# A change to a kernel

A Trainium2 kernel in raw Bass. Each change is traced through the code before it is run; then its result is given, and at the end why.

## The kernel

This version passes the check below. Parts that the changes do not touch are left out, as marked.

~~~python
from collections import namedtuple
from contextlib import ExitStack, contextmanager
import concourse.bass as bass
from concourse import mybir
F32 = mybir.dt.float32
I32 = mybir.dt.int32
U32 = mybir.dt.uint32
BF16 = mybir.dt.bfloat16
ACT = mybir.ActivationFunctionType
ALU = mybir.AluOpType
AX = mybir.AxisListType
N, D, E, ED = 3125, 256, 100000, 64
P = 128
NT = -(-N // P)
NP = NT * P
KB = D // P
SUBS = 2
# ... lines 18 to 20 left out
NI = 416
# ... lines 22 to 24 left out
WS = 16
WI = WS // SUBS
NW = NS // WS
PAD_DST = NP - 1
H, DH = 8, 32
# ... lines 30 to 33 left out
VW = DH + 1
KV = D + H * VW
# ... lines 36 to 39 left out
def hold(eng, sem, value, ticks):
    eng.wait_ge(sem, value)
    eng.sem_inc(ticks, 1)
# ... lines 43 to 54 left out
    sh.semaphores = 0
def stage_copy_edges(nc, sh, x, dst, src, ew):
    R, W = 125, E // 125
    with ExitStack() as ctx:
        def sb(name, shape, dt=F32):
            return ctx.enter_context(nc.sbuf_tensor(name, shape, dt))
        def sem(name):
            return ctx.enter_context(semaphore(nc, sh, name))
# ... lines 63 to 65 left out
        after = sb("after", [R, W], I32)
# ... lines 67 to 122 left out
def stage_sort(nc, sh, ef):
    J = EP // P
    BANKS = [(c, min(512, NP - c)) for c in range(0, NP, 512)]
    with ExitStack() as ctx:
        def sb(n, shape, dt=F32):
            return ctx.enter_context(nc.sbuf_tensor(f"sort_{n}", shape, dt))
        def sem(n):
            return ctx.enter_context(semaphore(nc, sh, f"sort_{n}"))
# ... lines 131 to 140 left out
        to = sb("to", [P, 1], I32)
# ... lines 142 to 145 left out
        bank = ctx.enter_context(nc.psum_tensor("sort_bank", [P, 7, 512], F32))
        turned = ctx.enter_context(nc.psum_tensor("sort_turned", [P, 512], F32))
        loaded = sem("loaded")
        made = sem("made")
# ... lines 150 to 163 left out
        with nc.Block() as block:
            @block.sync
            def _(sp):
                with sp.If(sp.value_load(sh.unsorted[0:1, 0:1], min_val=0, max_val=P) != 0):
# ... lines 168 to 170 left out
                    sp.sem_inc(column_out, 16)
                    with sp.Fori(0, J) as j:
# ... lines 173 to 176 left out
                        sp.dma_start(sh.ef_p[:, bass.ds(j * P, P)], column[:, :]).then_inc(column_out, 16)
                    sp.wait_ge(column_out, 16 * J + 16)
            @block.gpsimd
            def _(pool):
                with pool.If(pool.value_load(sh.unsorted[0:1, 0:1], min_val=0, max_val=P) != 0):
                    pool.iota(arrays[3][:, :], pattern=[[1, J]], base=0, channel_multiplier=J).then_inc(made, 1)
                    pool.iota(node_i[:, :], pattern=[[1, NP]], base=0, channel_multiplier=0).then_inc(made, 1)
                    pool.affine_select(out=earlier[:, :], in_=sh.ones[:, :], compare_op=ALU.is_gt, fill=0.0,
                                       base=0, pattern=[[1, P]], channel_multiplier=-1).then_inc(made, 1)
# ... lines 186 to 198 left out
            def _(pe):
                with pe.If(pe.value_load(sh.unsorted[0:1, 0:1], min_val=0, max_val=P) != 0):
# ... lines 201 to 204 left out
                    pe.wait_ge(made, 3)
# ... lines 206 to 211 left out
                    with pe.Fori(0, J) as j:
                        hold(pe, row_in, 16 * j + 16, pe_ticks)
                        pe.transpose(turned[0:ED, 0:P], row[:, :], sh.ident[:, :]).then_inc(turn_ready, 1)
            @block.vector
            def _(dve):
                with dve.If(dve.value_load(sh.unsorted[0:1, 0:1], min_val=0, max_val=P) != 0):
                    dve.memset(start[:, :], 0.0)
                    dve.wait_ge(loaded, 48)
                    dve.wait_ge(made, 3)
# ... lines 221 to 227 left out
                    dve.sem_inc(here_ready, 1)
# ... lines 229 to 236 left out
                    with dve.Fori(0, J) as j:
                        dve.tensor_scalar(here[:, :], node[:, :], dst_f[:, bass.ds(j, 1)], None, ALU.is_equal)
                        dve.drain()
                        dve.sem_inc(here_ready, 1)
# ... lines 241 to 243 left out
                        dve.sem_inc(here_ready, 1)
# ... lines 245 to 250 left out
                    dve.sem_inc(sent_out, 4)
                    with dve.Fori(0, J) as j:
# ... lines 253 to 257 left out
                        dve.sem_inc(send_ready, 1)
                    with dve.Fori(0, J) as j:
# ... lines 260 to 262 left out
                        dve.sem_inc(order_ready, 1)
# ... lines 264 to 266 left out
                        dve.sem_inc(column_ready, 1)
def stage_edge_tables(nc, sh):
    with ExitStack() as ctx:
        def sb(name, shape, dt=F32):
            return ctx.enter_context(nc.sbuf_tensor(name, shape, dt))
        def sem(name):
            return ctx.enter_context(semaphore(nc, sh, name))
# ... lines 274 to 281 left out
        tiles = sb("tiles", [P, 2, NCH])
        count = sb("count", [P, NCH])
        through = sb("through", [P, NCH])
        before = sb("before", [P, NCH])
# ... lines 286 to 308 left out
        bank = ctx.enter_context(nc.psum_tensor("bank", [P, 3, 512], F32))
        wide, turned = bank[:, 0:2, :], bank
# ... lines 311 to 322 left out
        ids_in = sem("ids_in")
# ... lines 324 to 330 left out
        with nc.Block() as block:
            @block.sync
            def _(sp):
                with nc.allow_non_contiguous_dma(reason="two words of each chunk"):
                    d = sh.dst_p.rearrange("(a c e) -> a c e", a=1, e=EC)
                    sp.dma_start(ends[:, 0, :], d[:, :, 0]).then_inc(ends_in, 16)
                    sp.dma_start(ends[:, 1, :], d[:, :, EC - 1]).then_inc(ends_in, 16)
                    sp.wait_ge(chunks_ready, 1)
# ... lines 339 to 345 stand in the diff
                    sp.dma_start(sh.xn_d[g * TU * P:(g + 1) * TU * P, :].rearrange("(t p) f -> p t f", p=P),
                                 sh.xn[:, g * TU:(g + 1) * TU, :]).then_inc(stored, 16)
                sp.wait_ge(goal_ready, 1)
                sp.dma_start(sh.goal_d.rearrange("(b p) e -> p b e", b=NBK), goal[0:HB, :, :]).then_inc(ids_in, 16)
                sp.wait_ge(key_ready, 1)
                sp.dma_start(sh.key_d.rearrange("(b p) e -> p b e", b=NBK), key[0:HB, :, :]).then_inc(ids_in, 16)
                sp.wait_ge(ids_in, 64)
                sp.wait_ge(stored, 16 * TG)
            @block.gpsimd
            def _(pool):
# ... lines 356 to 359 left out
                for b in range(NBK):
                    for to, of in ((dst_r[0:HB, b, :], sh.dst_p), (src_r[0:HB, b, :], sh.src_p),
                                   (rows[0:HB, 2, b, :], sh.ew_p)):
                        pool.indirect_dma_start(to, None, of.rearrange("(c e) -> c e", e=EC),
# ... lines 364 to 366 left out
            def _(pe):
# ... lines 368 to 371 left out
                for t in range(NT):
# ... lines 373 to 375 left out
                    for k in range(KB):
                        last = pe.transpose(norm_turned[:, t % TU, k * P:(k + 1) * P], sh.xn[:, t, k * P:(k + 1) * P],
                                            sh.ident[:, :])
                    last.then_inc(norm_turn_ready, 1)
                pe.wait_ge(rows_ready, 1)
                for a in range(3):
                    for b in range(NBK):
# ... lines 383 to 385 left out
                        for k in range(SUBS):
# ... lines 387 to 401 left out
            def _(dve):
# ... lines 403 to 479 left out
                for a, to in enumerate((sh.lane_of, sh.src_of, sh.weight_of)):
                    for n in range(2):
                        dve.wait_ge(turned_ready, 2 * a + n + 1)
                        dve.tensor_copy(to[:, n * 2 * HB * SUBS:(n + 1) * 2 * HB * SUBS]
                                        .rearrange("p (b i k) -> p b k i", b=2, k=SUBS),
                                        turned[:, (2 * a + n) % 3, 0:2 * HB * SUBS]
                                        .rearrange("p (b k i) -> p b k i", b=2, k=SUBS)).then_inc(turned_kept, 1)
def stage_norm(nc, sh, name, load=None, table=None, turn=True, source=None, to=None, gain=None, shift=None,
               table_stored=None):
    with ExitStack() as ctx:
        def sb(n, shape, dt=F32):
            return ctx.enter_context(nc.sbuf_tensor(f"{name}_{n}", shape, dt))
        def sem(n):
            return ctx.enter_context(semaphore(nc, sh, f"{name}_{n}"))
# ... lines 494 to 498 left out
        turned = ctx.enter_context(nc.psum_tensor(f"{name}_turned", [P, TU, 512], F32))
# ... lines 500 to 508 left out
        with nc.Block() as block:
            @block.sync
            def _(sp):
# ... lines 512 to 519 left out
                if table is not None:
                    for g in range(TG):
                        sp.wait_ge(rows_ready, TU * (g + 1))
                        sp.dma_start(table[g * TU * P:(g + 1) * TU * P, :].rearrange("(t p) f -> p t f", p=P),
                                     to[:, g * TU:(g + 1) * TU, :]).then_inc(table_stored, 16)
            @block.vector
            def _(dve):
# ... lines 527 to 529 left out
                if source is None:
                    dve.sem_inc(rows_ready, NT)
# ... lines 532 to 548 left out
            def _(act):
# ... lines 550 to 552 left out
                if turn:
                    if gain is not None:
                        act.wait_ge(affine_in, 32)
                    act.sem_inc(turn_used, TU)
                    with act.Fori(0, TG) as g:
                        for u in range(TU):
                            hold(act, turn_ready, TU * g + (u + 1), act_ticks)
                            if gain is None:
                                act.activation(sh.xt[:, :, bass.ds((TU * g + u) * P, P)],
                                               turned[:, u, 0:KB * P].rearrange("p (k n) -> p k n", k=KB),
                                               ACT.Copy).then_inc(turn_used, 1)
# ... lines 564 to 578 left out
def stage_aggregate(nc, sh, ef_t, we, be, wk, wv, wq_t, w_out, b_out, eps_w, gnn0_loads):
    HD = P
    UI = 2 * WI
    NB = UI * SUBS
# ... lines 583 to 585 left out
    W = D + 1
    WE = WS * P // 2
    BIG = 1.0e30
    with ExitStack() as ctx:
        def sb(n, shape, dt=F32):
            return ctx.enter_context(nc.sbuf_tensor(f"agg_{n}", shape, dt))
        def sem(n):
            return ctx.enter_context(semaphore(nc, sh, f"agg_{n}"))
        rows = sb("rows", [P, NB, W])
        member = sb("member", [P, NB // 2, P])
# ... lines 596 to 623 left out
        sums = ctx.enter_context(nc.psum_tensor("agg_sums", [P, 4, 512], F32))
# ... lines 625 to 632 left out
        added = sem("added")
# ... lines 634 to 664 left out
        with nc.Block() as block:
            @block.sync
            def _(sp):
# ... lines 668 to 671 left out
                def feats_load(n, p):
                    with sp.If(unsorted == 0):
                        sp.dma_start(feats[0:ED, p, :], ef_t[:, bass.ds(n * WE, WE)]).then_inc(feats_in[p], 16)
                    with sp.If(unsorted != 0):
                        sp.dma_start(feats[0:ED, p, :], sh.ef_p[:, bass.ds(n * WE, WE)]).then_inc(feats_in[p], 16)
# ... lines 677 to 683 left out
                for to, of in gnn0_loads:
                    sp.dma_start(to, of).then_inc(sh.gnn0_in, 16)
# ... lines 686 to 696 left out
                def ep_store(n, p):
                    sp.wait_ge(ep_ready, 2 * n + 2)
                    sp.dma_start(sh.ep_d[bass.ds(n * WI, WI)].rearrange("c p f -> p c f"),
                                 ep[:, p, :].rearrange("p (c f) -> p c f", c=WI)).then_inc(ep_out[p], 16)
# ... lines 701 to 727 left out
            def _(act):
# ... lines 729 to 744 left out
                act.sem_inc(ep_out[0], 16)
                act.sem_inc(ep_out[1], 16)
                items(0, KEYS_AT)
                for g, (c, w) in enumerate(COLS):
                    act.wait_ge(keys_ready, g + 1)
                    act.activation(kt[:, c:c + w], keys[:, g % 2, 0:w], ACT.Copy).then_inc(keys_kept, 1)
# ... lines 751 to 754 left out
                for t in range(NT):
# ... lines 756 to 758 left out
                    act.activation(ke[:, t % 2, :], turned[:, t % 2, 0:P], ACT.Copy).then_inc(turn_kept, 1)
# ... lines 760 to 770 left out
            def _(dve):
# ... lines 772 to 775 left out
                def add_sums(b):
                    _, tiles = nc.values_load_multi_w_load_instructions(
                        sh.tile_id[0:1, BI * b:BI * (b + 1)], engines=(mybir.EngineType.DVE,), min_val=0, max_val=NT - 1)
                    for n, t in enumerate(tiles):
                        dve.wait_ge(summed, WI + BI * b + n + 1)
                        a = sh.acc_rows[:, bass.ds(t, 1), 0:W].rearrange("p a w -> p (a w)")
                        dve.tensor_tensor(a, a, sums[:, n, 0:W], ALU.add).then_inc(added, 1)
# ... lines 783 to 801 left out
                dve.sem_inc(added, 4)
# ... lines 803 to 863 left out
            def _(pe):
# ... lines 865 to 873 left out
                def sum_items(b):
                    for j in range(BI * b, BI * (b + 1)):
                        pe.wait_ge(added, j + 1)
# ... lines 877 to 887 left out
                pe.sem_inc(summed, WI)
# ... lines 889 to 901 left out
                pe.wait_ge(added, 4 + UI * ZSUM_AT)
                def turn(t):
                    if t >= 2:
                        pe.wait_ge(turn_kept, t - 1)
                    pe.transpose(turned[:, t % 2, 0:P], kt[:, t * P:(t + 1) * P], sh.ident[:, :]).then_inc(turn_ready, 1)
# ... lines 907 to 943 left out
def stage_gnn0(nc, sh):
    NG = len(COLS)
    with ExitStack() as ctx:
        def sb(n, shape, dt=F32):
            return ctx.enter_context(nc.sbuf_tensor(f"gnn0_{n}", shape, dt))
        def ps(n, shape, dt=F32):
            return ctx.enter_context(nc.psum_tensor(f"gnn0_{n}", shape, dt))
        def sem(n):
            return ctx.enter_context(semaphore(nc, sh, f"gnn0_{n}"))
# ... lines 953 to 967 left out
        bank = ps("bank", [P, 4, 512])
# ... lines 969 to 1118 left out
FB = F1 // P
GT = 4
# ... lines 1121 to 1124 left out
        def sb(n, shape, dt=F32):
            return ctx.enter_context(nc.sbuf_tensor(f"gate_{n}", shape, dt))
        def sem(n):
            return ctx.enter_context(semaphore(nc, sh, f"gate_{n}"))
# ... lines 1129 to 1189 left out
GS = 256
EX = 8
# ... lines 1192 to 1195 left out
def stage_moe(nc, sh, w1_of, w2_of, b1_of, b2_of, function):
    A = GS // P
    with ExitStack() as ctx:
        def sb(n, shape, dt=F32):
            return ctx.enter_context(nc.sbuf_tensor(f"moe_{n}", shape, dt))
        def ps(n, shape, dt=F32):
            return ctx.enter_context(nc.psum_tensor(f"moe_{n}", shape, dt))
        def sem(n):
            return ctx.enter_context(semaphore(nc, sh, f"moe_{n}"))
        earlier = sb("earlier", [P, P])
        chosen = sb("chosen", [P, NT, EX])
        through = sb("through", [P, EX, NT])
        total = sb("total", [P, EX])
        before = sb("before", [P, EX])
# ... lines 1210 to 1213 left out
        at = sb("at", [P, NT, EX])
# ... lines 1215 to 1242 left out
        hidden = sb("hidden", [P, FB, GS])
# ... lines 1244 to 1247 left out
        bank, inverse = turned[:, 0], turned[:, 1]
        made = sem("made")
# ... lines 1250 to 1267 left out
        with nc.Block() as block:
# ... lines 1269 to 1281 left out
            def _(pool):
                pool.affine_select(out=earlier[:, :], in_=sh.ones[:, :], compare_op=ALU.is_gt, fill=0.0,
                                   base=0, pattern=[[1, P]], channel_multiplier=-1).then_inc(made, 1)
                pool.iota(pair_i[:, :, :], pattern=[[2 * P, NT], [1, 2]], base=1, channel_multiplier=2).then_inc(made, 1)
                pool.iota(spare_i[:, :], pattern=[[P, HI]], base=SPARE + 1, channel_multiplier=1).then_inc(made, 1)
# ... lines 1287 to 1308 left out
            def _(pe):
# ... lines 1310 to 1333 left out
                pe.wait_ge(made, 1)
                pe.wait_ge(total_ready, 1)
                pe.matmul(bank[:, 0:EX], earlier[:, :], total[:, :], start=True, stop=True)
                pe.matmul(bank[:, EX:2 * EX], sh.ones[:, :], total[:, :], start=True, stop=True).then_inc(summed, 1)
# ... lines 1338 to 1344 left out
                pe.sem_inc(turn_ready, 2)
                pe.sem_inc(down_ready, 2)
# ... lines 1347 to 1361 left out
            def _(act):
                def keep(q):
                    act.activation(cols[:, q, :, :].rearrange("p k n -> p (k n)"), turned[:, q, :], ACT.Copy
                                   ).then_inc(cols_ready, 1)
# ... lines 1366 to 1372 left out
                act.sem_inc(cols_ready, 1)
# ... lines 1374 to 1386 left out
            def _(dve):
# ... lines 1388 to 1394 left out
                dve.wait_ge(made, 3)
# ... lines 1396 to 1457 left out
                dve.sem_inc(y_ready, 2)
                dve.sem_inc(y_free, 2)
# ... lines 1460 to 1466 left out
def stage_ffg(nc, sh, w1_of, w2_of, b1_of, mix_gain):
    with ExitStack() as ctx:
        def sb(n, shape, dt=F32):
            return ctx.enter_context(nc.sbuf_tensor(f"ffg_{n}", shape, dt))
        def sem(n):
            return ctx.enter_context(semaphore(nc, sh, f"ffg_{n}"))
# ... lines 1473 to 1476 left out
        hidden = sb("hidden", [P, FB, GT * P])
# ... lines 1478 to 1499 left out
        with nc.Block() as block:
# ... lines 1501 to 1540 left out
            def _(act):
# ... lines 1542 to 1545 left out
                def keep(g):
                    act.wait_ge(turn_ready, g + 1)
                    c = g * GT * P
                    w = min(GROUPS[g][1] * P, N - c)
                    for k in range(KB):
                        last = act.activation(sh.xt[:, k, c:c + w], up[:, k, 0:w], ACT.Copy,
                                              accum_out=sh.col_sums[:, k, g:g + 1])
                        if w < GROUPS[g][1] * P:
                            last = act.activation(sh.xt[:, k, c + w:NP], up[:, k, w:NP - c], ACT.Copy)
                    last.then_inc(turn_kept, 1)
# ... lines 1556 to 1625 left out
def stage_ffx(nc, sh, w1_of, w2_of, b1_of, gamma, beta, out):
    with ExitStack() as ctx:
        def sb(n, shape, dt=F32):
            return ctx.enter_context(nc.sbuf_tensor(f"ffx_{n}", shape, dt))
        def sem(n):
            return ctx.enter_context(semaphore(nc, sh, f"ffx_{n}"))
# ... lines 1632 to 1635 left out
        hidden = sb("hidden", [P, FB, GT * P])
# ... lines 1637 to 1652 left out
        added = sem("added")
        stored = sem("stored")
        with nc.Block() as block:
            @block.sync
            def _(sp):
# ... lines 1658 to 1663 left out
                for g, tiles in GROUPS:
                    sp.wait_ge(added, g + 1)
# ... lines 1666 to 1718 left out
            def _(dve):
# ... lines 1720 to 1726 left out
                def finish(g):
# ... lines 1728 to 1740 left out
                    dve.tensor_tensor(sh.x[:, a, :], sh.x[:, a, :], sh.work[:, a, :], ALU.add).then_inc(added, 1)
# ... lines 1742 to 1767 left out
def stage_mid(nc, sh, w, bq, bk, bv, g5, s5, wk, wq, wv, wo, mbq, mbk, mbv, bo, g3, s3, gain3, shift3, b2):
    NG = len(COLS)
    NB = NG * KB
    YB, RB, TB, KVB, PB = 10, 8, 4, 4, 3
    LEAD = 2
    with ExitStack() as ctx:
        def sb(n, shape, dt=F32):
            return ctx.enter_context(nc.sbuf_tensor(f"mid_{n}", shape, dt))
        def ps(n, shape, dt=F32):
            return ctx.enter_context(nc.psum_tensor(f"mid_{n}", shape, dt))
        def sem(n):
            return ctx.enter_context(semaphore(nc, sh, f"mid_{n}"))
# ... lines 1780 to 1809 left out
        values = kv[:, :, D:KV].rearrange("p q (h v) -> p q h v", h=H)
# ... lines 1811 to 1817 left out
        bank = out[:, :, :, :].rearrange("p a b c -> p (a b) c")
# ... lines 1819 to 1869 left out
        with nc.Block() as block:
# ... lines 1871 to 1908 left out
            def _(pe):
# ... lines 1910 to 1920 left out
                def collect(t):
                    pe.wait_ge(phi_k_ready, t + 1)
                    rows = min(P, N - t * P)
                    for k in range(KB):
                        pe.matmul(zsum[:, k, 0:D], kr[0:rows, t % PB, k * P:(k + 1) * P], sh.xn[0:rows, t, :],
                                  start=(t == 0), stop=False, skip_group_check=True)
                        last = pe.matmul(zsum[:, k, D:D + 1], kr[0:rows, t % PB, k * P:(k + 1) * P], sh.ones[0:rows, 0:1],
                                         start=False, stop=(t == NT - 1), skip_group_check=True)
                    last.then_inc(zsummed, 1)
# ... lines 1930 to 2363 left out
def stage_flash(nc, sh, w1, w2, b1):
    G = WS // 4
    W = H * VW
    LO, HI_ = slice(0, D), slice(D, KV)
    BIG = 1.0e30
    with ExitStack() as ctx:
        def sb(n, shape, dt=F32):
            return ctx.enter_context(nc.sbuf_tensor(f"flash_{n}", shape, dt))
        def ps(n, shape, dt=F32):
            return ctx.enter_context(nc.psum_tensor(f"flash_{n}", shape, dt))
        def sem(n):
            return ctx.enter_context(semaphore(nc, sh, f"flash_{n}"))
        ring = sh.store[:, 0:2 * WS * KV].rearrange("p (s c) -> p s c", c=KV)
# ... lines 2377 to 2380 left out
        hidden = sb("hidden", [P, FB, P])
        goal = sb("goal", [P, 2, WS * P], BF16)
        mem_t = sb("mem_t", [P, 2, 512])
        member = sb("member", [P, 2, 4, P])
# ... lines 2385 to 2394 left out
        own_i = sb("own_i", [P, WS], I32)
        row_j = sb("row_j", [P, 1])
        row_i = sb("row_i", [P, 2], I32)
# ... lines 2398 to 2403 left out
        back = sb("back", [H, WS + 1])
        carry = sb("carry", [H, 2, WS])
        fall = sb("fall", [H, 1])
# ... lines 2407 to 2412 stand in the diff
        up = ps("up", [P, 512])
        down = ps("down", [P, 512])
        st, ends, carried, pt = small[:, 0:P], small[0:H, P:P + 2 * WS], small[:, 160:160 + 2 * WS], small[:, 192:192 + P + H]
# ... lines 2416 to 2443 left out
        sums_done = sem("sums_done")
        rescaled = sem("rescaled")
        added = sem("added")
        up_ready = sem("up_ready")
# ... lines 2448 to 2458 stand in the diff
            body(Window(0, 0, 1), None, None)
            for i in range(0, NT):
                body(Window(2 * i + 1, 1, i + 1), Window(2 * i, 0, i + 1), (i, 0))
# ... lines 2462 to 2464 left out
        with nc.Block() as block:
            @block.sync
            def _(sp):
# ... lines 2468 to 2471 left out
                def load(w, p, first=False):
                    if not first:
                        sp.wait_ge(off_ready, G * w - G)
                    sp.dma_start(goal[:, p, :], sh.goal_d[bass.ds(WI * w, WI), :].rearrange("(a i) e -> a (i e)", a=1)
# ... lines 2476 to 2478 left out
                    for n in range(WI):
                        c = sp.value_load(sh.chunk_id[0:1, bass.ds(WI * w + n, 1)], min_val=0, max_val=NCH - 1)
                        sp.dma_start(ep[:, p, n * SUBS:(n + 1) * SUBS, :].rearrange("p k d -> p (k d)"),
                                     sh.ep_d[bass.ds(c, 1)].rearrange("c p f -> p (c f)")).then_inc(ep_in[p], 16)
                    if not first:
                        sp.wait_ge(p_ready, w - 1)
                    lines = sh.flags_d[bass.ds(WS * w, WS)].rearrange("j n e -> j (n e)")
# ... lines 2486 to 2488 left out
                    sp.dma_start(steps[:, p, :], sh.steps_d[bass.ds(w, 1), :].to_broadcast([H, 4 * WS + 1])
# ... lines 2490 to 2493 left out
                for i in range(1, NT):
# ... lines 2495 to 2497 left out
                    sp.dma_start(xt_s[:, :, :], sh.xt_d[bass.ds(i, 1)].rearrange("t p k n -> p (t k) n")).then_inc(xt_in, 16)
                load(NW - 2, 0)
                load(NW - 1, 1)
                sp.wait_ge(sums_done, 2 * WI + WI * (NW - 1))
                sp.dma_start(sh.x[:, :, :], sh.x_d).then_inc(sh.x_back, 16)
                sp.wait_ge(sums_done, 2 * WI + WI * NW)
                sp.dma_start(sh.xn[:, :, :], sh.xn2_d).then_inc(sh.xn_back, 16)
            @block.gpsimd
            def _(pool):
                pool.iota(own_i[:, :], pattern=[[1, WS]], base=0, channel_multiplier=0).then_inc(iotas, 1)
                pool.iota(row_i[:, 0:1], pattern=[[1, 1]], base=0, channel_multiplier=1).then_inc(iotas, 1)
                def gather(w, p):
                    for g in range(G):
                        hold(pool, sums_done, WI * w + (2 * g + 2), pool_ticks)
                        for k in range(4):
                            s = p * WS + 4 * g + k
                            c = WS * w + 4 * g + k
                            pool.indirect_dma_start(ring[:, s, :], None, sh.kv_d,
# ... lines 2516 to 2521 left out
            def _(pe):
                pe.sem_inc(sums_done, 2 * WI)
                pe.sem_inc(down_ready, 1)
                pe.wait_ge(heads_ready, 1)
                pe.transpose(small[0:H, 0:P], row_head[:, :], sh.ident[:, :]).then_inc(heads_ready, 1)
                pe.wait_ge(heads_kept, 1)
                def ask(s, g, tiles):
                    pe.wait_ge(mem_t_ready, G * s.at + (g + 1))
                    if not (isinstance(s.at, int) and s.at == 0 and g == 0):
                        pe.wait_ge(mult_done, G * s.at + g)
                    for n in range(2):
                        t = tiles[2 * g + n]
                        for k in range(SUBS):
                            c = n * SUBS + k
# ... lines 2536 to 2557 stand in the diff
                        pe.wait_ge(exp_ready, a.at + 1)
                        pe.transpose(st, scaled[:, :], sh.ident[:, :]).then_inc(st_ready, 1)
                    if ffn is not None:
                        i, half = ffn
# ... lines 2562 to 2570 left out
                    if s is not None:
                        ask_tiles = tile_numbers(pe, s)
                    if a is not None:
                        pe.wait_ge(z_ready, a.at + 1)
# ... lines 2575 to 2578 left out
                    if a is not None:
                        pe.wait_ge(chain_ready, a.at + 1)
                        pe.matmul(carried, head_row[:, :], carry[:, :, :].rearrange("h a j -> h (a j)"),
                                  start=True, stop=True).then_inc(carry_ready, 1)
                    if ffn is not None:
                        pe.wait_ge(hidden_ready, 2 * i + (half + 2))
                        pe.wait_ge(down_added, i + 1)
                        for m in range(FB):
                            last = pe.matmul(down[:, 0:D], hidden[:, m, :], w2_s[:, half * FB + m, :],
                                             start=(half == 0 and m == 0), stop=(half == 1 and m == FB - 1))
                        last.then_inc(down_ready, 1)
                    if a is not None:
                        pe.wait_ge(p_ready, a.at + 1)
                        pe.transpose(pt[:, 0:P], low[:, :], sh.ident[:, :])
                        pe.matmul(pt[:, P:P + H], first_hot[:, :], diag[:, :], start=True, stop=True).then_inc(back_ready, 1)
# ... lines 2594 to 2622 stand in the diff
                act.sem_inc(hidden_ready, 1)
                act.sem_inc(exp_ready, 1)
                act.wait_ge(heads_ready, 2)
                act.activation(head_row[:, :], small[0:H, 0:P], ACT.Copy).then_inc(heads_kept, 1)
                def place(s, g):
                    n = G * s.at + g
                    if g == 0:
                        act.wait_ge(goal_in[s.side], 16 * s.turn)
                    if not (isinstance(n, int) and n < 2):
                        act.wait_ge(query_ready, n - 1)
                    act.activation(mem_t[:, g % 2, :], goal[:, s.side, g * 512:(g + 1) * 512], ACT.Abs,
# ... lines 2634 to 2637 left out
                def belong(a, g):
                    hold(act, sums_done, WI * a.at + (2 * g + 2 * WI - 2), act_ticks)
                    for k in range(4):
                        act.activation(member[:, g % 2, k, :], sh.lane[:, :], ACT.Abs, scale=-1.0,
                                       bias=sh.lane_of[:, bass.ds(WS * a.at + (4 * g + k), 1)])
                    act.drain()
# ... lines 2644 to 2653 stand in the diff
                        place(s, 0)
                    if s is not None:
                        place(s, 1)
                    if ffn is not None:
# ... lines 2658 to 2660 left out
                        act.wait_ge(down_ready, 2 * i + (half + 1))
                        for m in range(FB):
                            last = act.activation(hidden[:, m, :], up[:, m * P:(m + 1) * P], ACT.Relu,
                                                  bias=b1_s[:, half * FB + m:half * FB + m + 1])
# ... lines 2665 to 2697 stand in the diff
                dve.wait_ge(iotas, 2)
                dve.tensor_scalar(row_i[:, 1:2], row_i[:, 0:1], WS - 1, None, ALU.bitwise_and)
                dve.tensor_scalar(row_i[:, 0:1], row_i[:, 0:1], WS.bit_length() - 1, None, ALU.arith_shift_right)
# ... lines 2701 to 2704 left out
                dve.drain()
                dve.tensor_scalar(bar[:, :], own[:, :], row_j[:, 0:1], -4.0 * BIG, ALU.not_equal, ALU.mult)
                dve.tensor_scalar(row_head[:, :], own[:, 0:H], sides[:, 0:1], None, ALU.is_equal)
# ... lines 2708 to 2713 stand in the diff
                    dve.wait_ge(gathered[s.side][g], 64 * s.turn)
                    if g == 0:
                        dve.wait_ge(ep_in[s.side], 16 * WI * s.turn)
                    r = key_rows(s, g).rearrange("p k (h d) -> p k h d", h=H)
                    dve.tensor_tensor(r, r, ep[:, s.side, 4 * g:4 * g + 4, :].unsqueeze(2).to_broadcast([P, 4, H, DH]), ALU.add
                                      ).then_inc(add_done, 1)
                def mult(s, g):
                    dve.wait_ge(add_done, G * s.at + (g + 1))
                    dve.wait_ge(query_ready, G * s.at + (g + 1))
                    r = key_rows(s, g)
                    dve.tensor_tensor(r, r, query[:, :].rearrange("p (k f) -> p k f", k=4), ALU.mult).then_inc(mult_done, 1)
                def reduce(s, g):
                    dve.wait_ge(mult_done, G * s.at + (g + 1))
# ... lines 2727 to 2729 left out
                def scale(s):
                    dve.wait_ge(reduce_done, G * s.at + G)
                    dve.scalar_tensor_tensor(
                        out=scaled[:, :].rearrange("p (h j) -> p j h", h=H),
                        in0=dots[:, :].rearrange("p (j h) -> p j h", h=H), scalar=float(DH) ** -0.5,
                        in1=sh.weight_of[:, bass.ds(WS * s.at, WS)].unsqueeze(2).to_broadcast([P, WS, H]),
                        op0=ALU.mult, op1=ALU.mult).then_inc(scaled_ready, 1)
                def within(a):
                    dve.wait_ge(flags_in[a.side], 16 * (H + 1) * a.turn)
                    dve.wait_ge(st_ready, a.at + 1)
                    dve.tensor_tensor_scan(ahead[:, :], flags[:, a.side, 0, :], st, -BIG, ALU.add, ALU.max)
                    dve.drain()
                    dve.tensor_tensor_scan(top[:, ::-1], flags[:, a.side, 1, ::-1], ahead[:, ::-1], -BIG, ALU.add, ALU.max)
# ... lines 2743 to 2745 left out
                def across(a):
                    dve.wait_ge(ends_ready, a.at + 1)
                    dve.tensor_tensor_scan(run[:, 1:WS + 1], steps[:, a.side, WS:2 * WS], ends[:, 0:WS], run[:, 0:1],
                                           ALU.add, ALU.max)
                    dve.tensor_tensor_scan(back[:, WS - 1::-1], steps[:, a.side, 4 * WS - 1:3 * WS - 1:-1],
                                           ends[:, 2 * WS - 1:WS - 1:-1], -BIG, ALU.add, ALU.max)
                    dve.tensor_scalar(first_hot[:, :], sh.lane[0:H, :], steps[:, a.side, 4 * WS:4 * WS + 1], None, ALU.is_equal)
                    dve.drain()
                    dve.tensor_tensor(carry[:, 0, :], steps[:, a.side, 0:WS], run[:, 0:WS], ALU.add)
                    dve.tensor_tensor(carry[:, 1, :], steps[:, a.side, 2 * WS:3 * WS], back[:, 1:WS + 1], ALU.add)
                    dve.tensor_scalar(fall[:, :], run[:, 0:1], back[:, 0:1], 0.0, ALU.subtract, ALU.min)
                    dve.drain().then_inc(chain_ready, 1)
                    dve.tensor_scalar(diag[:, :], sh.ident[0:H, 0:H], fall[:, 0:1], None, ALU.mult)
                    dve.tensor_copy(run[:, 0:1], run[:, WS:WS + 1])
                def lower(a):
                    dve.wait_ge(carry_ready, a.at + 1)
# ... lines 2762 to 2765 left out
                    dve.drain()
                    for n in range(2):
                        dve.scalar_tensor_tensor(out=top[:, :], in0=flags[:, a.side, 2 + n, :], scalar=sides[:, n:n + 1],
# ... lines 2769 to 2778 stand in the diff
                    e = pa[:, 0:P].rearrange("p (h j) -> p j h", h=H)[:, 4 * g:4 * g + 4, :]
                    dve.tensor_tensor(r, r, e.unsqueeze(3).to_broadcast([P, 4, H, VW]), ALU.mult).then_inc(pv_ready, 1)
                def body(s, a, ffn):
                    if s is not None:
                        add(s, 0)
                    if a is not None:
                        within(a)
                        across(a)
                    if s is not None:
                        add(s, 1)
                    if a is not None:
                        lower(a)
# ... lines 2791 to 2798 stand in the diff
                        mult(s, 1)
                        add(s, 2)
                    if a is not None:
# ... lines 2802 to 2814 left out
                    if ffn is not None and ffn[1] == 1:
                        i = ffn[0]
                        dve.wait_ge(down_ready, 2 * i + 3)
                        w = sh.work[:, bass.ds(i, 1), :].rearrange("p a f -> p (a f)")
                        dve.tensor_tensor(w, w, down[:, 0:D], ALU.add).then_inc(down_added, 1)
                windows(dve, body)
def stage_attention_out(nc, sh, wo, bo, alpha, beta, b2, mix_shift):
    with ExitStack() as ctx:
        def sb(n, shape, dt=F32):
            return ctx.enter_context(nc.sbuf_tensor(f"ao_{n}", shape, dt))
        def sem(n):
            return ctx.enter_context(semaphore(nc, sh, f"ao_{n}"))
# ... lines 2827 to 2832 left out
        at = sb("at", [P, 2, KB, P])
        out = sb("out", [P, 2, D])
        turned = ctx.enter_context(nc.psum_tensor("ao_turned", [P, 2, 512], F32))
# ... lines 2836 to 2916 left out
def stage_route(nc, sh, wr, br, b2):
    X8 = 8
    CAPACITY = float(-(-N * 5 // (4 * X8)))
    with ExitStack() as ctx:
        def sb(n, shape, dt=F32):
            return ctx.enter_context(nc.sbuf_tensor(f"route_{n}", shape, dt))
        def sem(n):
            return ctx.enter_context(semaphore(nc, sh, f"route_{n}"))
# ... lines 2925 to 2935 left out
        bank = ctx.enter_context(nc.psum_tensor("route_bank", [P, 2, 512], F32))
# ... lines 2937 to 2942 left out
        with nc.Block() as block:
# ... lines 2944 to 2967 left out
            def _(dve):
# ... lines 2969 to 3015 left out
                dve.tensor_tensor(v[0:X8, 7, :], dense[0:X8, :], sh.ident[0:X8, 0:X8], ALU.mult)
# ... lines 3017 to 3019 left out
                dve.tensor_copy(sh.b2_row[:, :], bank[:, 1, 0:D])
def build(nc, a, out):
    with ExitStack() as ctx:
        def sb(name, shape, dt=F32):
            return ctx.enter_context(nc.sbuf_tensor(name, shape, dt))
# ... lines 3025 to 3028 left out
        sh = Shared()
        sh.first_semaphore, sh.semaphores = 150, 0
        sh.dst_p = dram("dst_p", (EP,), I32)
        sh.src_p = dram("src_p", (EP,), I32)
        sh.ew_p = dram("ew_p", (EP,))
        sh.order_d = dram("order_d", (EP,), I32)
        sh.ef_p = dram("ef_p", (ED, EP))
        sh.tile_d = dram("tile_d", (NI,), I32)
        sh.chunk_d = dram("chunk_d", (NI,), I32)
        sh.key_d = dram("key_d", (NI, EC))
        sh.goal_d = dram("goal_d", (NI, EC), BF16)
        sh.xn_d = dram("xn_d", (NP, D))
        sh.y_d = dram("y_d", (SPARE + NGS * GS, D))
        sh.kv_d = dram("kv_d", (NP, KV))
        sh.ep_d = dram("ep_d", (NCH, P, SUBS * DH))
        sh.flags_d = dram("flags_d", (NS, 4, P))
        sh.steps_d = dram("steps_d", (NW, 4 * WS + 1))
        sh.x_d = dram("x_d", (P, NT, D))
        sh.xn2_d = dram("xn2_d", (P, NT, D))
        sh.xt_d = dram("xt_d", (NT, P, KB, P))
        sh.ident = sb("ident", [P, P])
        sh.lane = sb("lane", [P, P])
        sh.unsorted = sb("unsorted", [1, 1], I32)
# ... lines 3052 to 3058 stand in the diff
        sh.weight_of = sb("weight_of", [P, NS])
        sh.store = sb("store", [P, 3 * NT * D])
        sh.x = sh.store[:, 0:NT * D].rearrange("p (t f) -> p t f", t=NT)
        sh.xn = sh.store[:, NT * D:2 * NT * D].rearrange("p (t f) -> p t f", t=NT)
        sh.xt = sh.store[:, 2 * NT * D:3 * NT * D].rearrange("p (k n) -> p k n", k=KB)
        sh.acc_rows = sb("acc", [P, NT, H * VW])
        sh.acc = sh.acc_rows[:, :, :].rearrange("p t (h v) -> p t h v", h=H)
        sh.beta = sb("beta", [P, 1])
        sh.pair = sb("pair", [P, NT, 2])
        sh.expert = sb("expert", [P, 2], I32)
        sh.share = sb("share", [P, 2])
        sh.col_sums = sb("col_sums", [P, KB, NGR])
        sh.gathered = [ctx.enter_context(nc.semaphore(f"gathered{q}")) for q in range(16)]
        sh.past = [0] * 16
        sh.met = [[ctx.enter_context(nc.semaphore(f"met{p}{g}")) for g in range(WS // 4)] for p in range(2)]
        sh.x_in = ctx.enter_context(nc.semaphore("x_in"))
        sh.gnn0_in = ctx.enter_context(nc.semaphore("gnn0_in"))
        sh.x_back = ctx.enter_context(nc.semaphore("x_back"))
        sh.xn_back = ctx.enter_context(nc.semaphore("xn_back"))
        sh.xn_stored = ctx.enter_context(nc.semaphore("xn_stored"))
# ... lines 3079 to 3094 left out
        stage_norm(nc, sh, "n1", source=sh.x, to=sh.xn, table=sh.xn_d, table_stored=sh.xn_stored)
# ... lines 3096 to 3107 left out
        sh.q = sb("q", [P, NT, D])
        sh.work = sb("work", [P, NT, D])
# ... lines 3110 to 3123 left out
        sh.b2_row = sb("b2_row", [P, D])
# ... lines 3125 to 3173 left out
~~~

## The check

Each version is built for the chip and then run in the instruction-level simulator with its race detector on. The run must end, and the outputs must be finite and agree with the reference within bounds. A version can fail by a data race, a semaphore race, a deadlock, NaN or inf, wrong values, a read of memory that it has not written, or a refusal by the build. The simulator fills memory that was never written with NaN and refuses most reads of bytes that still belong to an earlier tile. The race detector takes semaphore waits and drains, with what follows from them, as order. Queue order serves between TensorE's matmuls and transposes, except in the row-tile case below; on another engine it does not order a compute instruction's write after an earlier compute instruction's read, whatever the distance. It also counts as data races, when nothing orders them, two engines on one PSUM bank and 32-partition quadrant, reads included; two matmuls from different row tiles of one tiling mode into one bank and quadrant; and two Pool instructions in which different Q7 cores both read or both write the same 16 partitions, the cores being counted from each operand's start partition. A wait on an engine's compute instruction covers its earlier compute instructions. Most reads of SBUF or PSUM bytes last written under another tensor's name are refused, padding included.

## Change 1, to the kernel above

~~~diff
--- before.py
+++ after.py
@@ -339,7 +339,7 @@
                     sp.dma_start(sh.tile_d.rearrange("(b p) -> p b", b=NBK), tclip_i[0:HB, :]).then_inc(ids_out, 16)
                     sp.dma_start(sh.chunk_d.rearrange("(b p) -> p b", b=NBK), chunk_i[0:HB, :]).then_inc(ids_out, 16)
                 sp.wait_ge(ids_out, 32)
-                sp.dma_start(sh.tile_id[:, 0:NI], sh.tile_d.rearrange("(a i) -> a i", a=1)).then_inc(ids_in, 16)
+                sp.dma_start(sh.tile_id[0:1, :], sh.tile_d.rearrange("(a i) -> a i", a=1)).then_inc(ids_in, 16)
                 sp.dma_start(sh.chunk_id[:, 0:NI], sh.chunk_d.rearrange("(a i) -> a i", a=1)).then_inc(ids_in, 16)
                 for g in range(TG):
                     sp.wait_ge(norm_ready, TU * (g + 1))
@@ -2407,6 +2407,12 @@
         diag = sb("diag", [H, H])
         first_hot = sb("first_hot", [H, P])
         pa = sb("pa", [P, P + H])
+        clear_l = sb("clear_l", [1, P], BF16)
+        clear_r = sb("clear_r", [1, 1], BF16)
+        bank_id, open_id = sh.tile_id[32:33, :], sh.tile_id[64:65, :]
+        opens = hidden[0:1, :, :].rearrange("p m n -> p (m n)")[:, 0:NI]
+        turns = member[0:1].rearrange("p q k n -> p (q k n)")[:, 0:NI]
+        none = member[0:1].rearrange("p q k n -> p (q k n)")[:, 512:512 + NI]
         query = ps("query", [P, 4 * D])
         sums = ps("sums", [P, 3, 512])
         small = ps("small", [P, 512])
@@ -2448,11 +2454,20 @@
         hidden_ready = sem("hidden_ready")
         down_ready = sem("down_ready")
         down_added = sem("down_added")
+        banks_ready = sem("banks_ready")
+        def numbers(eng, w, table, least, most):
+            _, values = nc.values_load_multi_w_load_instructions(
+                table[0:1, bass.ds(WI * w.at, WI)], engines=[eng.engine], min_val=least, max_val=most,
+                skip_runtime_bounds_check_because="the table was made on the chip within these bounds")
+            return values
         def tile_numbers(eng, w):
-            _, values = nc.values_load_multi_w_load_instructions(
-                sh.tile_id[0:1, bass.ds(WI * w.at, WI)], engines=[eng.engine], min_val=0, max_val=NT - 1,
-                skip_runtime_bounds_check_because="the table was clamped to 0 .. NT - 1 when it was made")
-            return values
+            return numbers(eng, w, sh.tile_id, 0, NT - 1)
+        def bank_numbers(eng, w):
+            return numbers(eng, w, bank_id, 1, 2)
+        def open_numbers(eng, w):
+            return numbers(eng, w, open_id, 0, 2)
+        def running(bank):
+            return sums[:, bass.ds(bank, 1), 0:W].rearrange("p a w -> p (a w)")
         def after(s):
             return Window(s.at + 1, 1 - s.side, s.turn + s.side)
         def windows(eng, body):
@@ -2536,22 +2551,21 @@
                             last = pe.matmul(query[:, c * D:(c + 1) * D], mem_t[:, g % 2, c * P:(c + 1) * P],
                                              sh.q[:, bass.ds(t, 1), :], start=True, stop=True)
                     last.then_inc(query_ready, 1)
-                def collect(a, n):
-                    g = n // 2
+                def collect(a, g, banks, opened):
                     pe.wait_ge(member_ready, G * a.at + (g + 1))
                     pe.wait_ge(pv_ready, G * a.at + (g + 1))
-                    if n < 2:
-                        pe.wait_ge(added, WI * a.at + (n + 1))
-                    for k in range(SUBS):
-                        c = n % 2 * SUBS + k
-                        pe.matmul(sums[:, n % 3, 0:W], member[:, g % 2, c, :], ring[:, a.side * WS + 4 * g + c, HI_],
-                                  start=(k == 0), stop=False)
-                def fold(a, n, tiles):
-                    pe.wait_ge(rescaled, a.at + 1)
-                    pe.wait_ge(added, WI * a.at + (n + 2))
-                    pe.matmul(sums[:, n % 3, 0:W], sh.ident[:, :],
-                              sh.acc[:, bass.ds(tiles[n], 1), :, :].rearrange("p a h v -> p (a h v)"),
-                              start=False, stop=True).then_inc(sums_done, 1)
+                    if g == 0:
+                        pe.wait_ge(rescaled, a.at + 1)
+                    if WI * a.at + 2 * g > 0:
+                        pe.wait_ge(added, WI * a.at + 2 * g)
+                    for n in (2 * g, 2 * g + 1):
+                        pe.matmul(sums[:, bass.ds(opened[n], 1), 511:512].rearrange("p a w -> p (a w)"), clear_l[:, :], clear_r[:, :],
+                                  start=True, stop=True)
+                        for k in range(SUBS):
+                            c = n % 2 * SUBS + k
+                            last = pe.matmul(running(banks[n]), member[:, g % 2, c, :], ring[:, a.side * WS + 4 * g + c, HI_],
+                                             start=False, stop=(k == SUBS - 1), skip_group_check=True)
+                        last.then_inc(sums_done, 1)
                 def body(s, a, ffn):
                     if a is not None:
                         pe.wait_ge(scaled_ready, a.at + 1)
@@ -2594,29 +2608,19 @@
                     if s is not None:
                         ask(s, 1, ask_tiles)
                     if a is not None:
-                        tiles = tile_numbers(pe, a)
-                        collect(a, 0)
-                        fold(a, 0, tiles)
-                        collect(a, 1)
-                        fold(a, 1, tiles)
-                        collect(a, 2)
-                        collect(a, 3)
-                        fold(a, 2, tiles)
+                        banks, opened = bank_numbers(pe, a), open_numbers(pe, a)
+                        collect(a, 0, banks, opened)
                     if s is not None:
                         ask(s, 2, ask_tiles)
                     if a is not None:
-                        fold(a, 3, tiles)
-                        collect(a, 4)
-                        collect(a, 5)
-                        fold(a, 4, tiles)
+                        collect(a, 1, banks, opened)
                     if s is not None:
                         ask(s, 3, ask_tiles)
                     if a is not None:
-                        fold(a, 5, tiles)
-                        collect(a, 6)
-                        fold(a, 6, tiles)
-                        collect(a, 7)
-                        fold(a, 7, tiles)
+                        collect(a, 2, banks, opened)
+                        collect(a, 3, banks, opened)
+                    else:
+                        pe.wait_ge(banks_ready, 1)
                 windows(pe, body)
             @block.scalar
             def _(act):
@@ -2644,10 +2648,12 @@
                     act.activation(member[:, g % 2].rearrange("p k n -> p (k n)"),
                                    member[:, g % 2].rearrange("p k n -> p (k n)"), ACT.Relu, bias=sh.ones[:, 0:1],
                                    scale=-1.0).then_inc(member_ready, 1)
-                def keep(a, n, tiles):
-                    act.wait_ge(sums_done, WI * a.at + (2 * WI + n + 1))
+                def keep(a, n, tiles, banks):
+                    act.wait_ge(sums_done, WI * a.at + (2 * WI + n // 2 * 2 + 2))
+                    if n % 2 == 1:
+                        act.wait_ge(added, WI * a.at + n)
                     act.activation(sh.acc[:, bass.ds(tiles[n], 1), :, :].rearrange("p a h v -> p (a h v)"),
-                                   sums[:, n % 3, 0:W], ACT.Copy).then_inc(added, 1)
+                                   running(banks[n]), ACT.Copy).then_inc(added, 1)
                 def body(s, a, ffn):
                     more = s is not None and not (isinstance(s.at, int) and s.at == NW - 1)
                     if a is None:
@@ -2665,33 +2671,36 @@
                         last.then_inc(hidden_ready, 1)
                     if a is not None:
                         belong(a, 0)
-                        tiles = tile_numbers(act, a)
+                        tiles, banks = tile_numbers(act, a), bank_numbers(act, a)
                         act.wait_ge(back_ready, a.at + 1)
                         act.activation(pa[:, :], pt, ACT.Exp).then_inc(exp_ready, 1)
                         belong(a, 1)
-                        keep(a, 0, tiles)
+                        keep(a, 0, tiles, banks)
                     if s is not None:
                         place(s, 2)
                     if a is not None:
-                        keep(a, 1, tiles)
+                        keep(a, 1, tiles, banks)
                         belong(a, 2)
-                        keep(a, 2, tiles)
+                        keep(a, 2, tiles, banks)
                     if s is not None:
                         place(s, 3)
                     if a is not None:
-                        keep(a, 3, tiles)
+                        keep(a, 3, tiles, banks)
                         belong(a, 3)
-                        keep(a, 4, tiles)
                     if more:
                         place(after(s), 0)
                     if a is not None:
-                        for n in range(5, WI):
-                            keep(a, n, tiles)
+                        for n in range(4, WI):
+                            keep(a, n, tiles, banks)
+                    else:
+                        act.wait_ge(banks_ready, 1)
                 windows(act, body)
             @block.vector
             def _(dve):
-                dve.sem_inc(added, 2)
                 dve.sem_inc(down_added, 1)
+                dve.memset(clear_l[:, :], 0.0)
+                dve.memset(clear_r[:, :], 0.0)
+                dve.memset(sums[:, :, :], 0.0)
                 dve.memset(sh.acc[:, :, :, :], 0.0)
                 dve.memset(run[:, :], -BIG)
                 dve.memset(back[:, :], -BIG)
@@ -2708,6 +2717,27 @@
                 dve.drain()
                 dve.tensor_scalar(own[:, :], own[:, :], row_j[:, 0:1], None, ALU.is_equal)
                 dve.drain().then_inc(heads_ready, 1)
+                dve.tensor_copy(turns, sh.tile_id[0:1, :])
+                dve.memset(opens[:, 0:1], 1.0)
+                dve.memset(none, 0.0)
+                dve.drain()
+                dve.tensor_tensor(opens[:, 1:NI], turns[:, 1:NI], turns[:, 0:NI - 1], ALU.not_equal)
+                dve.drain()
+                dve.tensor_tensor_scan(turns, opens, none, 0.0, ALU.add, ALU.max)
+                dve.drain()
+                dve.tensor_copy(bank_id[:, :], turns)
+                dve.drain()
+                dve.tensor_scalar(bank_id[:, :], bank_id[:, :], 1, None, ALU.bitwise_and)
+                dve.drain()
+                dve.tensor_copy(turns, bank_id[:, :])
+                dve.drain()
+                dve.tensor_scalar(turns, turns, 1.0, None, ALU.add)
+                dve.drain()
+                dve.tensor_tensor(opens, opens, turns, ALU.mult)
+                dve.tensor_copy(bank_id[:, :], turns)
+                dve.drain()
+                dve.tensor_copy(open_id[:, :], opens)
+                dve.drain().then_inc(banks_ready, 1)
                 def key_rows(s, g):
                     return ring[:, s.side * WS + 4 * g:s.side * WS + 4 * g + 4, LO]
                 def add(s, g):
@@ -2769,10 +2799,11 @@
                                                  in1=top[:, :], op0=ALU.add, op1=ALU.max)
                         dve.drain()
                     dve.tensor_tensor(low[:, :], st, top[:, :], ALU.subtract).then_inc(p_ready, 1)
-                def rescale(a, tile):
+                def rescale(a, bank):
                     dve.wait_ge(exp_ready, a.at + 2)
-                    dve.wait_ge(added, WI * a.at + 2)
-                    r = sh.acc[:, bass.ds(tile, 1), :, :].rearrange("p a h v -> p (a h) v")
+                    if a.at > 0:
+                        dve.wait_ge(added, WI * a.at)
+                    r = running(bank).rearrange("p (h v) -> p h v", h=H)
                     dve.tensor_tensor(r, r, pa[:, P:P + H].unsqueeze(2).to_broadcast([P, H, VW]), ALU.mult).then_inc(rescaled, 1)
                 def weigh(a, g):
                     r = ring[:, a.side * WS + 4 * g:a.side * WS + 4 * g + 4, HI_].rearrange("p k (h v) -> p k h v", h=H)
@@ -2791,8 +2822,8 @@
                     if s is not None:
                         mult(s, 0)
                     if a is not None:
-                        tile = dve.value_load(sh.tile_id[0:1, bass.ds(WI * a.at, 1)], min_val=0, max_val=NT - 1)
-                        rescale(a, tile)
+                        bank = dve.value_load(bank_id[0:1, WI * a.at:WI * a.at + 1], min_val=1, max_val=2)
+                        rescale(a, bank)
                         weigh(a, 0)
                         weigh(a, 1)
                     if s is not None:
@@ -3052,7 +3083,7 @@
         sh.ones = sb("ones", [P, P])
         sh.ones_b = sb("ones_b", [1, P], BF16)
         sh.minus_row = sb("minus_row", [P, 1])
-        sh.tile_id = sb("tile_id", [1, NI], I32)
+        sh.tile_id = sb("tile_id", [P, NI], I32)
         sh.chunk_id = sb("chunk_id", [1, NI], I32)
         sh.src_of = sb("src_of", [P, NS + 2 * WS], I32)
         sh.lane_of = sb("lane_of", [P, NS])
~~~

### Trace

1. The diff, hunk by hunk.
- `tile_id` load now targets `sh.tile_id[0:1, :]`, as the tensor grows to `[P, NI]`.
- New SBUF `clear_l`, `clear_r`; views `bank_id` (partition 32), `open_id` (partition 64); scratch `opens` in `hidden`, `turns` and `none` in `member`.
- New semaphore `banks_ready`, loaders `bank_numbers`, `open_numbers`, view `running(bank)`.
- PE `collect` takes a group of two items. `fold` goes, with its waits `rescaled >= a+1` and `added >= 8a+n+2`, and the `n < 2` wait on `added`.
- PE body: the groups are interleaved with `ask`; a `banks_ready` wait ends the first body.
- ACT `keep` has a pairwise `sums_done` wait and reads `running`; same `banks_ready` wait.
- DVE drops `sem_inc(added, 2)`, adds memsets of the clears and of `sums`, and builds the tables.
- `rescale` works on PSUM rather than `sh.acc`.

2. Constants: `NI` = 416 and `WI` = 8, so there are 52 windows; `WS` = 16, `G` = 4, `W` = 8*33 = 264. `windows` uses `for i in range(0, NT)`, so `a.at` is a Python integer, and `if a.at > 0` and `WI * a.at:WI * a.at + 1` are well formed.

3. Scratch size. `member` holds 2*4*128 = 1024 words per row and `none` ends at 928. `hidden` holds FB*128. `FB` is F1//P, and the activation over `up[:, m * P:(m + 1) * P]` serves FB blocks. F1 is not printed; FB = 4 would give 512 >= 416, and that fills `up` exactly.

4. Table arithmetic. For tiles 0,0,1,1,2: `opens` = 1,0,1,0,1. The scan, (opens + state) max 0, gives 1,1,2,2,3. AND 1 gives 1,1,0,0,1; plus 1 gives 2,2,1,1,2. The product gives `open_id` = 2,0,1,0,2. Banks lie in 1..2 and opens in 0..2, inside three `sums` banks. The AND runs on int32, as it does for `row_i`. Each dependent pair has a `dve.drain()` between; the product and the following `tensor_copy(bank_id, turns)` only share a read. Two-input operations have both inputs on partition 0, so none mixes quadrants; moves to partitions 32 and 64 have one input.

5. Does another engine touch the scratch early? ACT writes `member` in `belong`, only when `a` is present, and `hidden` only with `ffn`. The first body has neither, and ends with `act.wait_ge(banks_ready, 1)`. `banks_ready` is raised on the final drain. PE has its own wait there, covering `clear_l`, `clear_r` and the tables. DVE loads `bank_id` after its own drain. Closed.

6. Clearing. The clear matmul has K = 1, M = 128, output column 511, `start=True`. The Trainium skill's PSUM page says such a matmul clears the bits of the whole 2 KiB bank over the quadrants written, not the data. All four quadrants are written. The following `start=False` matmul on columns 0..263 overwrites, and the second adds. With `opened` = 0 the clear lands in bank 0, which nothing reads. Item 0 always opens, as `opens[:, 0:1]` is 1. For a continued tile the bits stay set and the matmul adds onto what DVE rescaled; engine writes leave bits alone. The numbers hold. Both operands of the clear are bf16, legal. It starts at row 0, so no second row tile of its mode meets that bank.

7. PE against ACT on one bank. Window 0, group 0: no `added` wait; `rescaled >= 1` orders it after the DVE memset and rescale. Group 1 waits `added >= 2`, group 2 for 4, group 3 for 6; window 1 group 0 for 8. So every keep of earlier pairs has ended before PE writes again. `keep(a, n)` waits 8a+16+2(n//2)+2: n = 0 and 1 need 18, n = 6 and 7 need 24, with PE raising two per group on top of 16. Both items of a pair are then done, so no PE write overlaps an ACT read.

8. Is a bank overwritten before its tile is kept? Pair (A, B): A in bank 2, B in bank 1, both kept before the next pair. Pair (B, C): C takes bank 2 after A was kept. If both items share a tile, both keeps copy the complete pair sum, harmless duplicates. ACT writes to the same `acc` rows: odd n waits `added >= 8a+n`; even n inherits the order through PE's `added` wait. Closed.

9. Rescale. `dve.wait_ge(added, WI * a.at)` covers all keeps of window a-1, and those cover PE's sums. PE group 0 then waits `rescaled >= a+1`. Window 0 multiplies memset zeros. If item 0 opens a tile, the rescaled bank was already kept and is cleared next. `r` is one PSUM input with `pa` from SBUF, fp32 out: legal. The `sh.acc` memset precedes ACT's first keep through `rescaled` and `sums_done`.

10. Does the order of tiles matter now? A tile that returned after another would overwrite its earlier row sums, where the old fold added. The edges are sorted by destination, pads go to `PAD_DST` = 3199 in tile 24, and surplus items are clamped to NT-1, contiguous with it if their raw value exceeds it. The lines forming `tclip_i` are left out.

11. Deadlock search, middle window a, s = a+1. ACT keep0 needs collect 0, which needs `belong(a, 0)`, weigh 0 and rescale, all earlier. `belong(a, 2)` needs 8a+18: collect 0. keep2 needs collect 1, behind `ask(s, 2)`, which needs place 2 (before keep1) and mult 1. `belong(a, 3)` needs 8a+20: collect 1. keep4 needs collect 2, behind `ask(s, 3)`; place 3 precedes keep3, and collect 2 needs `added >= 8a+4`, met by keep3. Collect 3 needs 8a+6, met by keep5, which waits for collect 2 and keep4. `place(after(s), 0)` needs `query_ready` 4s+3, from `ask(s, 2)`. No cycle. The last window lacks `s` and only loses waits.

12. Ring reuse: `hold(pool, sums_done, 8w+2g+2)` means group g of window w-2 is complete; the increment sits on each item's last matmul. Counts agree. `added` now comes from ACT alone, and every printed waiter was recounted.

13. Resources: `tile_id` costs the same bytes as before, since the allocator reserves all partitions; the clears are small. PE holds 24 loaded numbers where 16 stood. Register supply and the semaphore total cannot be read from the printed lines.

14. No fault follows. The riskiest access is PE's write into `running(banks[n])` beside ACT's reads, closed by `pe.wait_ge(added, WI * a.at + 2 * g)`. Remaining doubt lies in register supply and contiguity of the tile table. The forecast is a pass.

Verdict before the run: it passes the check (chance of passing: 80 in 100).

### Result

The version passed the check. It also gave the right result on a Trainium2 chip.

## Why change 1 passed

A near version failed with a data race:

~~~text
RaceCondition: Single-core race (core 0)
WRITE(acc) without proper synchronization with prior op WRITE(acc) which is Activation instruction #1576, but this WRITE is only synchronized with Activation instructions through #1574.
Prior Instruction I-49023 : ACT Activation out=[dt.float32@acc_set:R[Activation_tmp_49021][[6600, 128], [1, 264]]] in=[dt.float32@flash_sums_set:R[Activation_tmp_49015][[1536, 128], [1, 264]], 0, 1, 0] func=ActivationFunctionType.Copy  update:S[flash_added]++1
[cut]
~~~

From that version to this one:

~~~diff
--- before.py
+++ after.py
@@ -2649,9 +2649,10 @@
                                    member[:, g % 2].rearrange("p k n -> p (k n)"), ACT.Relu, bias=sh.ones[:, 0:1],
                                    scale=-1.0).then_inc(member_ready, 1)
-                def keep(a, g, tiles, banks):
-                    act.wait_ge(sums_done, WI * a.at + (2 * WI + 2 * g + 2))
-                    for n in (2 * g, 2 * g + 1):
-                        act.activation(sh.acc[:, bass.ds(tiles[n], 1), :, :].rearrange("p a h v -> p (a h v)"),
-                                       running(banks[n]), ACT.Copy).then_inc(added, 1)
+                def keep(a, n, tiles, banks):
+                    act.wait_ge(sums_done, WI * a.at + (2 * WI + n // 2 * 2 + 2))
+                    if n % 2 == 1:
+                        act.wait_ge(added, WI * a.at + n)
+                    act.activation(sh.acc[:, bass.ds(tiles[n], 1), :, :].rearrange("p a h v -> p (a h v)"),
+                                   running(banks[n]), ACT.Copy).then_inc(added, 1)
                 def body(s, a, ffn):
                     more = s is not None and not (isinstance(s.at, int) and s.at == NW - 1)
@@ -2679,15 +2680,17 @@
                         place(s, 2)
                     if a is not None:
+                        keep(a, 1, tiles, banks)
                         belong(a, 2)
-                        keep(a, 1, tiles, banks)
+                        keep(a, 2, tiles, banks)
                     if s is not None:
                         place(s, 3)
                     if a is not None:
+                        keep(a, 3, tiles, banks)
                         belong(a, 3)
-                        keep(a, 2, tiles, banks)
                     if more:
                         place(after(s), 0)
                     if a is not None:
-                        keep(a, 3, tiles, banks)
+                        for n in range(4, WI):
+                            keep(a, n, tiles, banks)
                     else:
                         act.wait_ge(banks_ready, 1)
~~~

The tightest place is two neighbouring items of one tile. Both keeps then copy the same bank into the same `sh.acc` row, and both can pass the same `sums_done` value, since PE finishes the whole pair before either. The line that orders them is `if n % 2 == 1: act.wait_ge(added, WI * a.at + n)`: the odd keep starts only after the even one has raised `added`. Even keeps need no wait of their own. Keep 2 waits for `sums_done` 8a + 20, which PE raises only after `added >= 8a + 2`, so keep 1 has ended.

The near version issued both activations in one loop after a single wait. Its message names two writes of `acc`, the prior being Activation instruction #1576, with the later one synchronized only through #1574. The later write is not named; it is likely the second activation of the pair. The deciding rule is from the check and the message: queue order on this engine does not order the two writes.

The kernel before the change was protected by `fold`: its `pe.wait_ge(added, WI * a.at + (n + 2))`, with 2 added at the start, let the sum of item n be finished, and so kept, only after the n earlier keeps of its window.

On a chip the near version was not run. When the rows coincide, both keeps copy the same completed sum.

The trace in hindsight. Step 8 decided it: it saw that both items can share a tile and write the same `acc` row, and closed odd n with `added >= 8a+n` and even n through PE's `added` wait. Recounted, keep 3 waits for `added` 8a + 3, the three keeps 0 to 2 of its window, and keep 2 inherits 8a + 2. Step 7 rightly closed the bank side, though its table of waits leaves the odd wait to step 8. Step 3 guessed FB = 4, step 10 rested on the left-out clamp lines, and step 13 left registers and semaphores open; the pass in the check and the right result on the chip settle these for this case.

To carry over. When two results become ready under one semaphore value and are copied to rows chosen at run time, check whether the rows can coincide and whether a wait separates the two copies, even on one Activation queue.
